# Ordering waits for buffers reused across slots in a five-engine pipelined four-layer kernel (per-subject linear, gated experts, adapter with layer norm, attention)

A Trainium2 kernel in raw Bass, reviewed for correctness before it was run.

## The reference

~~~python
import numpy as np
import jax
import jax.numpy as jnp
def _softmax(x, axis=-1):
    return jax.nn.softmax(x, axis=axis)
def _gelu(x):
    return jax.nn.gelu(x, approximate=True)
def _silu(x):
    return jax.nn.silu(x)
def _sigmoid(x):
    return jax.nn.sigmoid(x)
def _layernorm(x, axis=-1, eps=1e-05):
    m = jnp.mean(x, axis=axis, keepdims=True)
    v = jnp.var(x, axis=axis, keepdims=True)
    return (x - m) / jnp.sqrt(v + eps)
def _scatter_add(tgt, idx, src, axis=0):
    return tgt.at[idx].add(src)
def _segment_sum(src, seg, n):
    return jax.ops.segment_sum(src, seg, n)
kernel_name = 'mk_cond_resid_d4_seqx_r8_7d1d31'
def setup_inputs(seed: int=0):
    np.random.seed(seed)
    _w = jnp.asarray
    def _rec_inputs():
        import jax
        import jax.numpy as jnp
        _rk = jax.random.key(seed)
        x = -0.0003929 + 0.9999 * jax.random.normal(jax.random.fold_in(_rk, 1), (32, 128, 128), jnp.float32)
        _lenS = 128 - jax.random.randint(jax.random.fold_in(_rk, 7), (32,), 0, max(1, 128 // 4) + 1, jnp.int32)
        _lenS2 = 128 - jax.random.randint(jax.random.fold_in(_rk, 8), (32,), 0, max(1, 128 // 4) + 1, jnp.int32)
        itok_B_0_7 = jax.random.randint(jax.random.fold_in(_rk, 11), (32,), 0, 8, jnp.int32)
        itok_B_0_2 = jax.random.randint(jax.random.fold_in(_rk, 12), (32,), 0, 3, jnp.int32)
        itok_B_0_6 = jax.random.randint(jax.random.fold_in(_rk, 13), (32,), 0, 7, jnp.int32)
        fside_BxSxS_0 = 4.13588e-05 + 0.999923 * jax.random.normal(jax.random.fold_in(_rk, 14), (32, 128, 128), jnp.float32)
        itok_B_0_5 = jax.random.randint(jax.random.fold_in(_rk, 15), (32,), 0, 6, jnp.int32)
        return (x, itok_B_0_7, itok_B_0_2, itok_B_0_6, fside_BxSxS_0, itok_B_0_5)
    x, itok_B_0_7, itok_B_0_2, itok_B_0_6, fside_BxSxS_0, itok_B_0_5 = _rec_inputs()
    def _L0_cond_setup():
        import jax, jax.numpy as jnp
        import numpy as np
        S, O, H = (8, 128, 128)
        B, N = (32, 64)
        key = jax.random.key(seed)
        k1, k2, k3, k4 = jax.random.split(key, 4)
        x = jax.random.normal(k1, (B, N, H), dtype=jnp.float32)
        subject_id = jax.random.randint(k2, (B,), 0, S)
        wbound = jnp.sqrt(2.0 / 6.0) * jnp.sqrt(3.0 / H)
        weight = jax.random.uniform(k3, (S, O, H), minval=-wbound, maxval=wbound, dtype=jnp.float32)
        bbound = 1.0 / jnp.sqrt(H)
        bias = jax.random.uniform(k4, (S, O), minval=-bbound, maxval=bbound, dtype=jnp.float32)
        return {'x': x, 'subject_id': subject_id, 'weight': weight, 'bias': bias}
    _L0_cond_all = _L0_cond_setup()
    _L0_cond_in = {k: v for k, v in _L0_cond_all.items() if k in ('weight', 'bias')}
    del _L0_cond_all
    def _L1_cond_setup():
        import jax, jax.numpy as jnp
        import numpy as np
        B, S, D, F, E = (8, 256, 128, 512, 5)
        def _dense(x, wi_, wo_):
            return jax.nn.relu(x @ wi_) @ wo_
        key = jax.random.key(seed)
        ks = jax.random.split(key, 9)
        sc = 0.02
        return {'hidden_states': jax.random.normal(ks[0], (B, S, D), jnp.float32), 'type_label': jax.random.randint(ks[1], (B,), 0, E, jnp.int32), 'wi': jax.random.normal(ks[2], (E, D, F), jnp.float32) * sc, 'wo': jax.random.normal(ks[3], (E, F, D), jnp.float32) * sc, 'swi': jax.random.normal(ks[4], (2, D, F), jnp.float32) * sc, 'swo': jax.random.normal(ks[5], (2, F, D), jnp.float32) * sc, 'g1': jax.random.normal(ks[6], (3 * D, D), jnp.float32) * sc, 'g2': jax.random.normal(ks[7], (D, 3), jnp.float32) * sc}
    _L1_cond_all = _L1_cond_setup()
    _L1_cond_in = {k: v for k, v in _L1_cond_all.items() if k in ('wi', 'wo', 'swi', 'swo', 'g1', 'g2')}
    del _L1_cond_all
    def _L2_cond_setup():
        import jax, jax.numpy as jnp
        import numpy as np
        N_PROFILES = 8
        HIDDEN = 128
        BOTTLENECK = 128
        EPS = 1e-05
        key = jax.random.key(seed)
        ks = jax.random.split(key, 8)
        B, S, H, K, P = (16, 256, HIDDEN, BOTTLENECK, N_PROFILES)
        down_w = jax.random.normal(ks[0], (P, H, K), dtype=jnp.float32) * (1.0 / np.sqrt(H))
        down_b = jax.random.normal(ks[1], (P, K), dtype=jnp.float32) * 0.01
        up_w = jax.random.normal(ks[2], (P, K, H), dtype=jnp.float32) * (1.0 / np.sqrt(K))
        up_b = jax.random.normal(ks[3], (P, H), dtype=jnp.float32) * 0.01
        ln_g = jnp.ones((P, H), dtype=jnp.float32)
        ln_b = jnp.zeros((P, H), dtype=jnp.float32)
        hidden = jax.random.normal(ks[4], (B, S, H), dtype=jnp.float32)
        profile_ids = jax.random.randint(ks[5], (B,), 0, P)
        return {'hidden': hidden, 'profile_ids': profile_ids, 'down_w': down_w, 'down_b': down_b, 'up_w': up_w, 'up_b': up_b, 'ln_g': ln_g, 'ln_b': ln_b}
    _L2_cond_all = _L2_cond_setup()
    _L2_cond_in = {k: v for k, v in _L2_cond_all.items() if k in ('down_w', 'down_b', 'up_w', 'up_b', 'ln_g', 'ln_b')}
    del _L2_cond_all
    def _L3_cond_setup():
        import jax, jax.numpy as jnp
        import numpy as np
        B, S, D = (8, 128, 128)
        NUM_STAGES = 6
        key = jax.random.key(seed)
        k1, k2, k3, k4, k5 = jax.random.split(key, 5)
        return {'query': jax.random.normal(k1, (B, S, D), dtype=jnp.float32), 'key': jax.random.normal(k2, (B, S, D), dtype=jnp.float32), 'value': jax.random.normal(k3, (B, S, D), dtype=jnp.float32), 'braak_embed': jax.random.normal(k4, (NUM_STAGES, D), dtype=jnp.float32), 'braak_stages': jax.random.randint(k5, (B,), 0, NUM_STAGES, dtype=jnp.int64)}
    _L3_cond_all = _L3_cond_setup()
    _L3_cond_in = {k: v for k, v in _L3_cond_all.items() if k in ('braak_embed',)}
    del _L3_cond_all
    return {'x': x, 'itok_B_0_7': itok_B_0_7, 'itok_B_0_2': itok_B_0_2, 'itok_B_0_6': itok_B_0_6, 'fside_BxSxS_0': fside_BxSxS_0, 'itok_B_0_5': itok_B_0_5, 'L0_cond_weight': _L0_cond_in['weight'], 'L0_cond_bias': _L0_cond_in['bias'], 'L1_cond_wi': _L1_cond_in['wi'], 'L1_cond_wo': _L1_cond_in['wo'], 'L1_cond_swi': _L1_cond_in['swi'], 'L1_cond_swo': _L1_cond_in['swo'], 'L1_cond_g1': _L1_cond_in['g1'], 'L1_cond_g2': _L1_cond_in['g2'], 'L2_cond_down_w': _L2_cond_in['down_w'], 'L2_cond_down_b': _L2_cond_in['down_b'], 'L2_cond_up_w': _L2_cond_in['up_w'], 'L2_cond_up_b': _L2_cond_in['up_b'], 'L2_cond_ln_g': _L2_cond_in['ln_g'], 'L2_cond_ln_b': _L2_cond_in['ln_b'], 'L3_cond_braak_embed': _L3_cond_in['braak_embed']}
def reference(x, itok_B_0_7, itok_B_0_2, itok_B_0_6, fside_BxSxS_0, itok_B_0_5, L0_cond_weight, L0_cond_bias, L1_cond_wi, L1_cond_wo, L1_cond_swi, L1_cond_swo, L1_cond_g1, L1_cond_g2, L2_cond_down_w, L2_cond_down_b, L2_cond_up_w, L2_cond_up_b, L2_cond_ln_g, L2_cond_ln_b, L3_cond_braak_embed):
    import jax
    import jax.numpy as jnp
    def _L0_cond_ref(x, subject_id, weight, bias):
        import jax, jax.numpy as jnp
        import numpy as np
        S, O, H = (8, 128, 128)
        B, N = (32, 64)
        W = weight[subject_id]
        b = bias[subject_id]
        y = jnp.einsum('bnh,boh->bno', x, W) + b[:, None, :]
        return y
    def _L1_cond_ref(hidden_states, type_label, wi, wo, swi, swo, g1, g2):
        import jax, jax.numpy as jnp
        import numpy as np
        B, S, D, F, E = (8, 256, 128, 512, 5)
        def _dense(x, wi_, wo_):
            return jax.nn.relu(x @ wi_) @ wo_
        x = hidden_states
        s0 = _dense(x, swi[0], swo[0])
        s1 = _dense(x, swi[1], swo[1])
        wi_sel = wi[type_label]
        wo_sel = wo[type_label]
        h = jax.nn.relu(jnp.einsum('bsd,bdf->bsf', x, wi_sel))
        eo = jnp.einsum('bsf,bfd->bsd', h, wo_sel)
        gate_in = jnp.concatenate([eo[:, 0], s0[:, 0], s1[:, 0]], axis=-1)
        w = jax.nn.softmax(jax.nn.relu(gate_in @ g1) @ g2, axis=-1)
        w = w[:, :, None, None]
        return eo * w[:, 0] + s0 * w[:, 1] + s1 * w[:, 2]
    def _L2_cond_ref(hidden, profile_ids, down_w, down_b, up_w, up_b, ln_g, ln_b):
        import jax, jax.numpy as jnp
        import numpy as np
        N_PROFILES = 8
        HIDDEN = 128
        BOTTLENECK = 128
        EPS = 1e-05
        Wd = down_w[profile_ids]
        bd = down_b[profile_ids][:, None]
        Wu = up_w[profile_ids]
        bu = up_b[profile_ids][:, None]
        g = ln_g[profile_ids][:, None]
        b = ln_b[profile_ids][:, None]
        z = jax.nn.relu(jnp.einsum('bsh,bhk->bsk', hidden, Wd) + bd)
        y = hidden + jnp.einsum('bsk,bkh->bsh', z, Wu) + bu
        mu = jnp.mean(y, axis=-1, keepdims=True)
        var = jnp.mean(jnp.square(y - mu), axis=-1, keepdims=True)
        return (y - mu) * jax.lax.rsqrt(var + EPS) * g + b
    def _L3_cond_ref(query, key, value, braak_embed, braak_stages):
        import jax, jax.numpy as jnp
        import numpy as np
        B, S, D = (8, 128, 128)
        NUM_STAGES = 6
        bias = braak_embed[braak_stages][..., None]
        q = query + bias
        attn = jnp.einsum('bsd,btd->bst', q, key)
        attn = jax.nn.softmax(attn, axis=-1)
        return jnp.einsum('bst,btd->bsd', attn, value)
    x = x + _L0_cond_ref(x, itok_B_0_7, L0_cond_weight, L0_cond_bias)
    x = x + _L1_cond_ref(x, itok_B_0_2, L1_cond_wi, L1_cond_wo, L1_cond_swi, L1_cond_swo, L1_cond_g1, L1_cond_g2)
    x = x + _L2_cond_ref(x, itok_B_0_6, L2_cond_down_w, L2_cond_down_b, L2_cond_up_w, L2_cond_up_b, L2_cond_ln_g, L2_cond_ln_b)
    x = x + _L3_cond_ref(x, fside_BxSxS_0, fside_BxSxS_0, L3_cond_braak_embed, itok_B_0_5)
    return x
_drawn_inputs = setup_inputs
def setup_inputs(seed=0):
    import zlib
    import numpy as np
    out = dict(_drawn_inputs(seed))
    spreads = {'L2_cond_ln_g': (1.0, 0.2), 'L2_cond_ln_b': (0.0, 0.1)}
    factors = {'L1_cond_g1': 8.0, 'L1_cond_g2': 8.0, 'L2_cond_down_b': 8.0, 'L2_cond_up_b': 8.0}
    for name, (base, spread) in spreads.items():
        noise = np.random.default_rng([zlib.crc32(name.encode()), seed]).standard_normal(out[name].shape)
        drawn = base * np.exp(spread * noise) if base else spread * noise
        out[name] = jnp.asarray(drawn.astype(out[name].dtype))
    for name, factor in factors.items():
        out[name] = (out[name] * factor).astype(out[name].dtype)
    return out
~~~

## The kernel before

This version failed with a data race:

~~~text
RaceCondition: Single-core race (core 0)
WRITE(x1T) without proper synchronization with prior op READ(x1T) which is DVE instruction #45, but this WRITE is only synchronized with DVE instructions through #44.
Prior Instruction I-2861 : DVE TensorScalarPtr wait:S[acc_ready]>=3 out=[dt.float32@x2T_set:[[512, 128], [1, 128]]] in=[dt.float32@acc_sb_set+1024:[[3072, 128], [1, 128]], dt.float32@gate_set:[[12, 128], [1, 1]], dt.float32@x1T_set:[[1024, 128], [1, 128]]] op0=AluOpType.mult reverse0=False op1=AluOpType.add reverse1=False apply_transpose=False is_tensor_scalar_addr=False is_scalar_tensor_tensor=True is_tensor_tensor_scan=False negate_second_output=False 
Current Instruction I-2869 : DVE TensorScalarPtr wait:S[b0_sel_ready]>=3 out=[dt.float32@x1T_set:[[1024, 128], [1, 128]]] in=[dt.float32@misc0_set:[[512, 128], [1, 128]], dt.float32@b0_sel_set:[[4, 128], [1, 1]], dt.float32@xT_set:[[512, 128], [1, 128]]] op0=AluOpType.add reverse0=False op1=AluOpType.add reverse1=False apply_transpose=False is_tensor_scalar_addr=False is_scalar_tensor_tensor=True is_tensor_tensor_scan=False negate_second_output=False 
~~~

~~~python
from contextlib import ExitStack
import concourse.bass as bass
from concourse import mybir
F32 = mybir.dt.float32
F32R = mybir.dt.float32r
I32 = mybir.dt.int32
ALU = mybir.AluOpType
ACT = mybir.ActivationFunctionType
AX = mybir.AxisListType
GB = 4
UNITS = 12
NSH = 8
EPS = 1e-5
RSQRT_MAGIC = float(0x5F3759DF)
NEWTON = 3
LN_STEPS = 3 + 3 * NEWTON
WRAP_FIRST, WRAP_LAST = 2, 7
def after(eng, sem, count):
    if isinstance(count, int) and count <= 0:
        return
    eng.wait_ge(sem, count)
class Slot:
    def __init__(self, i, p, h, prep, mlp, prev, attn):
        self.i, self.p, self.h = i, p, h
        self.prep = prep
        self.mlp = mlp
        self.prev = prev
        self.attn = attn
def run_slots(eng, body, before_slot=None):
    for i, flags in ((-1, (1, 0, 0, 0)), (0, (1, 1, 0, 0)), (1, (1, 1, 1, 0))):
        if before_slot:
            before_slot(i)
        body(Slot(i, i % 2, i // 2, *flags))
    with eng.Fori(WRAP_FIRST // 2, (WRAP_LAST + 1) // 2) as pair:
        for p in range(2):
            body(Slot(pair * 2 + p, p, pair, 1, 1, 1, 1))
    body(Slot(8, 0, 4, 0, 0, 1, 1))
    body(Slot(9, 1, 4, 0, 0, 0, 1))
def build(nc, x, id7, id2, id6, side, id5, w0, b0, wi, wo, swi, swo, g1, g2,
          down_w, down_b, up_w, up_b, ln_g, ln_b, embed, out):
    B, N, D = x.shape
    E, _, F = wi.shape
    P0, P2, P3 = w0.shape[0], down_w.shape[0], embed.shape[0]
    FC = F // D
    W = GB * N
    NG = B // GB
    RAW = F + FC * D
    assert N == D == 128 and W == 512 and FC == 4 and NG == 8
    with ExitStack() as ctx:
        def sb(name, shape, dt=F32):
            return ctx.enter_context(nc.sbuf_tensor(name, shape, dt))
        def sem(name):
            return ctx.enter_context(nc.semaphore(name))
        shared = sb("shared", [128, 2, 2, RAW], F32R)
        experts = sb("experts", [128, E, 2, RAW], F32R)
        w0_table = sb("w0_table", [128, P0, 128])
        ln_table = sb("ln_table", [128, 3, P2, 128])
        columns = sb("columns", [128, 3, B])
        g1_sb = sb("g1_sb", [128, 3, 128])
        g2_sb = sb("g2_sb", [128, 3])
        ident = sb("ident", [128, 128])
        ones = sb("ones", [128, 128])
        ids = sb("ids", [1, 4, B], I32)
        stage = sb("stage", [128, 2, RAW])
        w0_raw = sb("w0_raw", [128, P0, 128])
        ids_rows = sb("ids_rows", [P0, 3, B], I32)
        row_i = sb("row_i", [P0, 1], I32)
        row_f = sb("row_f", [P0, 1])
        onehot = sb("onehot", [P0, 3, B])
        bias_rows = sb("bias_rows", [P0, 3, 128])
        esel = sb("esel", [128, GB, 2, RAW], F32R)
        w0_sel = sb("w0_sel", [128, GB, 128])
        wd_sel = sb("wd_sel", [128, GB, 128])
        wu_sel = sb("wu_sel", [128, GB, 128])
        b0_sel = sb("b0_sel", [128, GB])
        bd_sel = sb("bd_sel", [128, GB])
        em_sel = sb("em_sel", [128, GB])
        xin = sb("xin", [128, 2, GB, 128])
        keys = sb("keys", [128, 2, GB, 128])
        xT = sb("xT", [128, W])
        x1T = sb("x1T", [128, 2, W])
        x1h = sb("x1h", [128, 2, W], F32R)
        x1l = sb("x1l", [128, 2, W], F32R)
        hid_hi = sb("hid_hi", [128, 4, W], F32R)
        hid_lo = sb("hid_lo", [128, 4, W], F32R)
        acc_sb = sb("acc_sb", [128, 2, 3, W])
        gprod = sb("gprod", [128, GB, 3])
        gmax = sb("gmax", [128, GB])
        gsub = sb("gsub", [128, GB, 3])
        gexp = sb("gexp", [128, GB, 3])
        gsum = sb("gsum", [128, GB])
        grec = sb("grec", [128, GB])
        gate = sb("gate", [128, GB, 3])
        x2T = sb("x2T", [128, W])
        x2n = sb("x2n", [128, W])
        x2b = sb("x2b", [128, W])
        zT = sb("zT", [128, W])
        y = sb("y", [128, W])
        stats = sb("stats", [128, GB, 6])
        meanvar = sb("meanvar", [128, GB, 2])
        var = sb("var", [128, GB])
        half = sb("half", [128, GB], I32)
        rstd = sb("rstd", [128, GB])
        nt = sb("nt", [128, 2, GB])
        yn = sb("yn", [128, W])
        yg = sb("yg", [128, W])
        x3 = sb("x3", [128, W])
        qT = sb("qT", [128, W])
        kT = sb("kT", [128, W])
        negmax = sb("negmax", [128, GB])
        probs = sb("probs", [128, W])
        psums = sb("psums", [128, GB])
        prec = sb("prec", [128, GB])
        pT = sb("pT", [128, W])
        o_sb = sb("o_sb", [128, W])
        hid_ps = [ctx.enter_context(nc.psum_tensor(f"hid_ps{n}", [128, W], F32)) for n in range(3)]
        acc_ps = [ctx.enter_context(nc.psum_tensor(f"acc_ps{n}", [128, W], F32)) for n in range(3)]
        misc = [ctx.enter_context(nc.psum_tensor(f"misc{n}", [128, W], F32)) for n in range(2)]
        ids_in = sem("ids_in")
        idrows_in = sem("idrows_in")
        w0_in = sem("w0_in")
        gates_in = sem("gates_in")
        lntab_in = sem("lntab_in")
        stage_in = [sem("stage_in0"), sem("stage_in1")]
        consts = sem("consts")
        w0t_done = sem("w0t_done")
        w0tab_ready = sem("w0tab_ready")
        rowf_ready = sem("rowf_ready")
        onehot_ready = sem("onehot_ready")
        cols_done = sem("cols_done")
        cols_ready = sem("cols_ready")
        tab_hi = sem("tab_hi")
        tab_lo = sem("tab_lo")
        x_in = [sem("x_in0"), sem("x_in1")]
        k_in = [sem("k_in0"), sem("k_in1")]
        w0_sel_in = sem("w0_sel_in")
        l2w_in = sem("l2w_in")
        esel_in = [sem(f"esel_in{b}") for b in range(GB)]
        stored = sem("stored")
        hid_done = sem("hid_done")
        out_done = sem("out_done")
        kt_done, xt_done, g1_done, x3t_done = sem("kt_done"), sem("xt_done"), sem("g1_done"), sem("x3t_done")
        g2_done, qk_done, l0_done, pt_done = sem("g2_done"), sem("qk_done"), sem("l0_done"), sem("pt_done")
        x2n_done, z_done, pv_done, y_done = sem("x2n_done"), sem("z_done"), sem("pv_done"), sem("y_done")
        hi_ready = sem("hi_ready")
        acc_ready = sem("acc_ready")
        kt_ready, xt_ready, qt_ready = sem("kt_ready"), sem("xt_ready"), sem("qt_ready")
        gexp_ready, probs_ready, x1h_ready = sem("gexp_ready"), sem("probs_ready"), sem("x1h_ready")
        pt_ready, x2n_ready, zt_ready = sem("pt_ready"), sem("x2n_ready"), sem("zt_ready")
        lo_ready = sem("lo_ready")
        gprod_ready, gmax_ready, gsub_ready = sem("gprod_ready"), sem("gmax_ready"), sem("gsub_ready")
        gate_steps, mixed = sem("gate_steps"), sem("mixed")
        negmax_ready, x1_ready, prec_ready = sem("negmax_ready"), sem("x1_ready"), sem("prec_ready")
        o_ready, y_ready = sem("o_ready"), sem("y_ready")
        stats_ready, meanvar_ready = sem("stats_ready"), sem("meanvar_ready")
        ln_steps, yn_ready = sem("ln_steps"), sem("yn_ready")
        b0_sel_ready, bd_sel_ready, em_sel_ready = sem("b0_sel_ready"), sem("bd_sel_ready"), sem("em_sel_ready")
        yg_steps, x3_ready = sem("yg_steps"), sem("x3_ready")
        x1l_ready, x2b_ready = sem("x1l_ready"), sem("x2b_ready")
        block = ctx.enter_context(nc.Block())
        def cols(t, b):
            return t[:, b * 128:(b + 1) * 128]
        TABLES = [(shared[:, e], swi[e], swo[e]) for e in range(2)] + \
                 [(experts[:, e], wi[e], wo[e]) for e in range(E)]
        @block.sync
        def _(sp):
            for n, t in enumerate((id7, id2, id6, id5)):
                sp.dma_start(ids[0:1, n, :], t.rearrange("(a b) -> a b", a=1)).then_inc(ids_in, 16)
            sp.dma_start(w0_raw[:, :, :], w0.rearrange("s o h -> o s h")).then_inc(w0_in, 16)
            def load_x(g, p):
                first = (g * GB) % B
                sp.dma_start(xin[:, p], x[bass.ds(first, GB)].rearrange("b n d -> n b d")).then_inc(x_in[p], 16)
            def load_w0(g):
                for b in range(GB):
                    who = sp.value_load(ids[0:1, 0, bass.ds((g * GB + b) % B, 1)], min_val=0, max_val=P0 - 1)
                    sp.dma_start(w0_sel[:, b, :], w0_table[:, bass.ds(who, 1), :]).then_inc(w0_sel_in, 16)
            def load_stage(n):
                if n >= 2:
                    sp.wait_ge(tab_lo, n - 1)
                sp.dma_start(stage[:, n % 2, 0:F], TABLES[n][1]).then_inc(stage_in[n % 2], 16)
                sp.dma_start(stage[:, n % 2, F:RAW].rearrange("p (c d) -> p c d", c=FC),
                             TABLES[n][2].rearrange("(c p) d -> p c d", p=128)).then_inc(stage_in[n % 2], 16)
            load_x(0, 0)
            for n, (t, rows) in enumerate(((id7, P0), (id6, P2), (id5, P3))):
                sp.dma_start(ids_rows[0:rows, n, :], t.partition_broadcast(rows)).then_inc(idrows_in, 16)
            for n, (t, rows) in enumerate(((b0, P0), (down_b, P2), (embed, P3))):
                sp.dma_start(bias_rows[0:rows, n, :], t).then_inc(idrows_in, 16)
            load_stage(0)
            load_stage(1)
            sp.wait_ge(ids_in, 64)
            sp.wait_ge(w0tab_ready, 2)
            load_w0(0)
            for n, t in enumerate((up_b, ln_g, ln_b)):
                sp.dma_start(ln_table[:, n], t.partition_broadcast(128)).then_inc(lntab_in, 16)
            sp.dma_start(g1_sb[:, :, :], g1.rearrange("(c p) j -> p c j", p=128)).then_inc(gates_in, 16)
            sp.dma_start(g2_sb[:, :], g2).then_inc(gates_in, 16)
            for n in range(2, 2 + E):
                load_stage(n)
            def slot(s):
                i, p, h = s.i, s.p, s.h
                if s.prev:
                    after(sp, y_done, i - 1)
                    for b in range(GB):
                        who = sp.value_load(ids[0:1, 2, bass.ds(i * GB - GB + b, 1)], min_val=0, max_val=P2 - 1)
                        sp.dma_start(wd_sel[:, b, :], down_w[bass.ds(who, 1)].rearrange("s h k -> (s h) k")).then_inc(l2w_in, 16)
                        sp.dma_start(wu_sel[:, b, :], up_w[bass.ds(who, 1)].rearrange("s k h -> (s k) h")).then_inc(l2w_in, 16)
                if s.mlp:
                    for b in range(GB):
                        after(sp, out_done, i * UNITS - GB + b + 1)
                        who = sp.value_load(ids[0:1, 1, bass.ds(i * GB + b, 1)], min_val=0, max_val=E - 1)
                        sp.dma_start(esel[:, b].rearrange("p t f -> p (t f)").bitcast(F32),
                                     experts[:, bass.ds(who, 1)].rearrange("p e t f -> p (e t f)").bitcast(F32)).then_inc(esel_in[b], 16)
                if s.prev:
                    after(sp, pv_done, i - 2)
                    sp.dma_start(keys[:, 1 - p], side[bass.ds(i * GB - GB, GB)].rearrange("b n d -> n b d")).then_inc(k_in[1 - p], 16)
                if s.prep:
                    after(sp, xt_done, i + 1)
                    load_x(i + 2, p)
                    after(sp, l0_done, i + 2)
                    load_w0(i + 2)
                if s.attn:
                    after(sp, o_ready, i - 1)
                    sp.dma_start(out[bass.ds(i * GB - 2 * GB, GB)].rearrange("b n d -> n b d"),
                                 o_sb[:, :].rearrange("n (b d) -> n b d", b=GB)).then_inc(stored, 16)
            def tables_first(i):
                if i == 0:
                    sp.wait_ge(tab_lo, 2 + E)
            run_slots(sp, slot, tables_first)
            sp.wait_ge(x_in[0], 16 * (NG // 2 + 1))
            sp.wait_ge(x_in[1], 16 * (NG // 2 + 1))
            sp.wait_ge(w0_sel_in, 16 * GB * (NG + 2))
            sp.wait_ge(stored, 16 * NG)
        @block.tensor
        def _(pe):
            def transposes(bank, src, done):
                for b in range(GB):
                    mm = pe.transpose(cols(bank, b), src(b), ident[:, :])
                mm.then_inc(done, 1)
            pe.wait_ge(consts, 3)
            pe.wait_ge(w0_in, 16)
            for half_ in range(2):
                transposes(misc[half_], lambda b: w0_raw[:, half_ * GB + b, :], w0t_done)
            pe.wait_ge(idrows_in, 96)
            pe.wait_ge(onehot_ready, 1)
            for n, rows in enumerate((P0, P2, P3)):
                mm = pe.matmul(hid_ps[0][:, n * B:(n + 1) * B], bias_rows[0:rows, n, :], onehot[0:rows, n, :],
                               start=True, stop=True)
            mm.then_inc(cols_done, 1)
            pe.wait_ge(w0tab_ready, 2)
            def hidden(k, s):
                i, p = s.i, s.p
                bank = hid_ps[k % 3]
                if k == 0:
                    pe.wait_ge(x1h_ready, i + 1)
                    pe.wait_ge(x1l_ready, i + 1)
                    if isinstance(i, int) and i == 0:
                        pe.wait_ge(cols_ready, 1)
                after(pe, lo_ready, i * UNITS + k - 2)
                if k < NSH:
                    e, c = k // FC, k % FC
                    if isinstance(i, int) and i == 0 and c == 0:
                        pe.wait_ge(tab_lo, e + 1)
                    w_hi, w_lo = cols(shared[:, e, 0], c), cols(shared[:, e, 1], c)
                    pe.matmul(bank[:, :], w_hi, x1h[:, p], start=True, stop=False)
                    pe.matmul(bank[:, :], w_lo, x1h[:, p], start=False, stop=False)
                    mm = pe.matmul(bank[:, :], w_hi, x1l[:, p], start=False, stop=True)
                else:
                    b = k - NSH
                    pe.wait_ge(esel_in[b], i * 16 + 16)
                    xh, xl = cols(x1h[:, p], b), cols(x1l[:, p], b)
                    for c in range(FC):
                        w_hi, w_lo = cols(esel[:, b, 0], c), cols(esel[:, b, 1], c)
                        pe.matmul(cols(bank, c), w_hi, xh, start=True, stop=False)
                        pe.matmul(cols(bank, c), w_lo, xh, start=False, stop=False)
                        mm = pe.matmul(cols(bank, c), w_hi, xl, start=False, stop=True)
                mm.then_inc(hid_done, 1)
            def output(k, i):
                pe.wait_ge(lo_ready, i * UNITS + k + 1)
                h_hi, h_lo = hid_hi[:, k % 4], hid_lo[:, k % 4]
                if k < NSH:
                    e, c = k // FC, k % FC
                    if c == 0:
                        after(pe, acc_ready, i * 3 - 2 + e)
                    w_hi, w_lo = cols(shared[:, e, 0], FC + c), cols(shared[:, e, 1], FC + c)
                    pe.matmul(acc_ps[e][:, :], w_hi, h_hi, start=(c == 0), stop=False)
                    pe.matmul(acc_ps[e][:, :], w_lo, h_hi, start=False, stop=False)
                    mm = pe.matmul(acc_ps[e][:, :], w_hi, h_lo, start=False, stop=(c == FC - 1))
                else:
                    b = k - NSH
                    if b == 0:
                        after(pe, acc_ready, i * 3)
                    o = cols(acc_ps[2], b)
                    for c in range(FC):
                        w_hi, w_lo = cols(esel[:, b, 0], FC + c), cols(esel[:, b, 1], FC + c)
                        pe.matmul(o, w_hi, cols(h_hi, c), start=(c == 0), stop=False)
                        pe.matmul(o, w_lo, cols(h_hi, c), start=False, stop=False)
                        mm = pe.matmul(o, w_hi, cols(h_lo, c), start=False, stop=(c == FC - 1))
                mm.then_inc(out_done, 1)
            def piece(t, s):
                i, p, h = s.i, s.p, s.h
                bank = misc[t % 2]
                if t == 0 and s.attn:
                    pe.wait_ge(k_in[p], h * 16)
                    after(pe, o_ready, i - 2)
                    transposes(bank, lambda b: keys[:, p, b, :], kt_done)
                if t == 1 and s.prep:
                    pe.wait_ge(x_in[1 - p], (h + 1 + p) * 16)
                    after(pe, y_ready, i - 1)
                    transposes(bank, lambda b: xin[:, 1 - p, b, :], xt_done)
                if t == 2 and s.prev:
                    if isinstance(i, int) and i == 1:
                        pe.wait_ge(gates_in, 32)
                    pe.wait_ge(acc_ready, i * 3)
                    after(pe, kt_ready, i - 2 + 1)
                    for n, a in enumerate((2, 0, 1)):
                        tok0 = acc_sb[:, 1 - p, a].rearrange("d (b n) -> d b n", b=GB)[:, :, 0]
                        mm = pe.matmul(bank[:, 0:GB], g1_sb[:, n, :], tok0, start=(n == 0), stop=(n == 2))
                    mm.then_inc(g1_done, 1)
                if t == 3 and s.attn:
                    pe.wait_ge(x3_ready, i - 1)
                    after(pe, xt_ready, i + 2) if s.prep else None
                    transposes(bank, lambda b: cols(x3, b), x3t_done)
                if t == 4 and s.prev:
                    pe.wait_ge(gprod_ready, i)
                    mm = pe.matmul(bank[:, 0:GB * 3], ones[:, :], gprod[:, :, :].rearrange("j b k -> j (b k)"),
                                   start=True, stop=True)
                    mm.then_inc(g2_done, 1)
                if t == 5 and s.attn:
                    pe.wait_ge(qt_ready, i - 1)
                    pe.wait_ge(kt_ready, i - 1)
                    for b in range(GB):
                        mm = pe.matmul(cols(bank, b), cols(qT, b), cols(kT, b), start=True, stop=True)
                    mm.then_inc(qk_done, 1)
                if t == 6 and s.prep:
                    pe.wait_ge(xt_ready, i + 2)
                    pe.wait_ge(w0_sel_in, (i + 2) * (16 * GB))
                    if s.prev:
                        pe.wait_ge(gsub_ready, i)
                    for b in range(GB):
                        mm = pe.matmul(cols(bank, b), w0_sel[:, b, :], cols(xT, b), start=True, stop=True)
                    mm.then_inc(l0_done, 1)
                if t == 7 and s.attn:
                    pe.wait_ge(probs_ready, i - 1)
                    transposes(bank, lambda b: cols(probs, b), pt_done)
                if t == 8 and s.prev:
                    pe.wait_ge(mixed, i * 3)
                    if s.prep:
                        pe.wait_ge(x1_ready, i + 2)
                    transposes(bank, lambda b: cols(x2T, b), x2n_done)
                if t == 9 and s.prev:
                    pe.wait_ge(l2w_in, i * (32 * GB))
                    if s.attn:
                        pe.wait_ge(pt_ready, i - 1)
                    for b in range(GB):
                        mm = pe.matmul(cols(bank, b), wd_sel[:, b, :], cols(x2T, b), start=True, stop=True)
                    mm.then_inc(z_done, 1)
                if t == 10 and s.attn:
                    pe.wait_ge(pt_ready, i - 1)
                    if s.prev:
                        pe.wait_ge(x2n_ready, i)
                    for b in range(GB):
                        mm = pe.matmul(cols(bank, b), cols(pT, b), keys[:, p, b, :], start=True, stop=True)
                    mm.then_inc(pv_done, 1)
                if t == 11 and s.prev:
                    pe.wait_ge(zt_ready, i)
                    for b in range(GB):
                        mm = pe.matmul(cols(bank, b), cols(zT, b), wu_sel[:, b, :], start=True, stop=True)
                    mm.then_inc(y_done, 1)
            def slot(s):
                for t in range(UNITS):
                    if s.mlp:
                        hidden(t, s)
                    if t >= 2 and s.mlp:
                        output(t - 2, s.i)
                    if t < 2 and s.prev:
                        output(t + UNITS - 2, s.i - 1)
                    piece(t, s)
            run_slots(pe, slot)
        @block.scalar
        def _(act):
            for half_ in range(2):
                act.wait_ge(w0t_done, half_ + 1)
                act.activation(w0_table[:, half_ * GB:(half_ + 1) * GB, :].rearrange("p s o -> p (s o)"),
                               misc[half_][:, :], ACT.Copy).then_inc(w0tab_ready, 1)
            def table_hi(n):
                act.wait_ge(stage_in[n % 2], 32 * (n // 2 + 1))
                act.activation(TABLES[n][0][:, 0], stage[:, n % 2], ACT.Copy).then_inc(tab_hi, 1)
            def setup(i):
                if i == -1:
                    table_hi(0)
                    table_hi(1)
                if i == 0:
                    for n in range(2, 2 + E):
                        table_hi(n)
            def slot(s):
                i, p = s.i, s.p
                def relu_hi(k):
                    act.wait_ge(hid_done, i * UNITS + k + 1)
                    after(act, out_done, i * UNITS + k - 3)
                    act.activation(hid_hi[:, k % 4], hid_ps[k % 3][:, :], ACT.Relu).then_inc(hi_ready, 1)
                def acc_out(a, g, q):
                    act.wait_ge(out_done, g * UNITS + (FC, 2 * FC, UNITS)[a])
                    if a == 0:
                        after(act, mixed, g * 3 - 3)
                    act.activation(acc_sb[:, q, a], acc_ps[a][:, :], ACT.Copy).then_inc(acc_ready, 1)
                for t in range(UNITS):
                    if s.mlp:
                        relu_hi(t)
                    if t == 0 and s.attn:
                        act.wait_ge(kt_done, i - 1)
                        after(act, qk_done, i - 2)
                        act.activation(kT[:, :], misc[0][:, :], ACT.Copy).then_inc(kt_ready, 1)
                    if t == 1 and s.prev:
                        acc_out(2, i - 1, 1 - p)
                    if t == 1 and s.prep:
                        act.wait_ge(xt_done, i + 2)
                        after(act, x1_ready, i + 1)
                        act.activation(xT[:, :], misc[1][:, :], ACT.Copy).then_inc(xt_ready, 1)
                    if t == 3 and s.attn:
                        act.wait_ge(x3t_done, i - 1)
                        act.wait_ge(em_sel_ready, i - 1)
                        for b in range(GB):
                            op = act.activation(cols(qT, b), cols(misc[1], b), ACT.Identity, bias=em_sel[:, b:b + 1])
                        op.then_inc(qt_ready, 1)
                    if t == 5 and s.prev:
                        act.wait_ge(gsub_ready, i)
                        act.activation(gexp[:, :, :], gsub[:, :, :], ACT.Exp).then_inc(gexp_ready, 1)
                    if t == 5 and s.mlp:
                        acc_out(0, i, p)
                    if t == 6 and s.attn:
                        act.wait_ge(negmax_ready, i - 1)
                        for b in range(GB):
                            op = act.activation(cols(probs, b), cols(misc[1], b), ACT.Exp, bias=negmax[:, b:b + 1],
                                                accum_out=psums[:, b:b + 1])
                        op.then_inc(probs_ready, 1)
                    if t == 7 and s.prep:
                        act.wait_ge(x1_ready, i + 2)
                        act.activation(x1h[:, 1 - p], x1T[:, 1 - p], ACT.Copy).then_inc(x1h_ready, 1)
                    if t == 7 and s.attn:
                        act.wait_ge(pt_done, i - 1)
                        act.activation(pT[:, :], misc[1][:, :], ACT.Copy).then_inc(pt_ready, 1)
                    if t == 8 and s.prev:
                        act.wait_ge(x2n_done, i)
                        after(act, x3_ready, i - 1)
                        act.activation(x2n[:, :], misc[0][:, :], ACT.Copy).then_inc(x2n_ready, 1)
                    if t == 9 and s.mlp:
                        acc_out(1, i, p)
                    if t == 9 and s.prev:
                        act.wait_ge(z_done, i)
                        act.wait_ge(bd_sel_ready, i)
                        after(act, y_done, i - 1)
                        for b in range(GB):
                            op = act.activation(cols(zT, b), cols(misc[1], b), ACT.Relu, bias=bd_sel[:, b:b + 1])
                        op.then_inc(zt_ready, 1)
            run_slots(act, slot, setup)
        @block.vector
        def _(dve):
            dve.wait_ge(consts, 4)
            dve.tensor_copy(row_f[:, :], row_i[:, :]).then_inc(rowf_ready, 1)
            dve.wait_ge(rowf_ready, 1)
            dve.wait_ge(idrows_in, 96)
            for n, rows in enumerate((P0, P2, P3)):
                op = dve.tensor_scalar(onehot[0:rows, n, :], ids_rows[0:rows, n, :], row_f[0:rows, :], None, ALU.is_equal)
            op.then_inc(onehot_ready, 1)
            dve.wait_ge(cols_done, 1)
            dve.tensor_copy(columns[:, :, :].rearrange("p n b -> p (n b)"), hid_ps[0][:, 0:3 * B]).then_inc(cols_ready, 1)
            def table_lo(n):
                dve.wait_ge(tab_hi, n + 1)
                dve.tensor_tensor(TABLES[n][0][:, 1], stage[:, n % 2], TABLES[n][0][:, 0].bitcast(F32),
                                  ALU.subtract).then_inc(tab_lo, 1)
            def setup(i):
                if i == -1:
                    table_lo(0)
                    table_lo(1)
                if i == 0:
                    for n in range(2, 2 + E):
                        table_lo(n)
            def per_batch(a):
                return a.unsqueeze(2).broadcast_to([128, GB, 3])
            def ln_rstd(g):
                n = [0]
                def chained(op):
                    op.then_inc(ln_steps, 1)
                    n[0] += 1
                    dve.wait_ge(ln_steps, g * LN_STEPS + n[0])
                dve.wait_ge(meanvar_ready, g + 1)
                chained(dve.tensor_scalar(var[:, :], meanvar[:, :, 1], EPS, None, ALU.add))
                chained(dve.tensor_scalar(half[:, :], var[:, :].bitcast(I32), 1, None, ALU.arith_shift_right))
                chained(dve.tensor_scalar(rstd[:, :].bitcast(I32), half[:, :], -1.0, RSQRT_MAGIC, ALU.mult, ALU.add))
                for _ in range(NEWTON):
                    chained(dve.tensor_tensor(nt[:, 0], rstd[:, :], rstd[:, :], ALU.mult))
                    chained(dve.scalar_tensor_tensor(out=nt[:, 1], in0=nt[:, 0], scalar=-0.5, in1=var[:, :],
                                                     op0=ALU.mult, op1=ALU.mult))
                    chained(dve.scalar_tensor_tensor(out=rstd[:, :], in0=nt[:, 1], scalar=1.5, in1=rstd[:, :],
                                                     op0=ALU.add, op1=ALU.mult))
            def slot(s):
                i, p = s.i, s.p
                def relu_lo(k):
                    dve.wait_ge(hi_ready, i * UNITS + k + 1)
                    dve.scalar_tensor_tensor(out=hid_lo[:, k % 4], in0=hid_ps[k % 3][:, :], scalar=0.0,
                                             in1=hid_hi[:, k % 4].bitcast(F32), op0=ALU.max, op1=ALU.subtract).then_inc(lo_ready, 1)
                def mix(n):
                    src = x1T[:, 1 - p] if n == 0 else x2T[:, :]
                    for b in range(GB):
                        op = dve.scalar_tensor_tensor(out=cols(x2T, b), in0=cols(acc_sb[:, 1 - p, (2, 0, 1)[n]], b),
                                                      scalar=gate[:, b, n:n + 1], in1=cols(src, b), op0=ALU.mult, op1=ALU.add)
                    op.then_inc(mixed, 1)
                if s.attn:
                    dve.wait_ge(stats_ready, i - 1)
                for t in range(UNITS):
                    if s.mlp:
                        relu_lo(t)
                    if t == 0 and s.attn:
                        for b in range(GB):
                            op = dve.bn_aggr(meanvar[:, b, :], stats[:, b, :])
                        op.then_inc(meanvar_ready, 1)
                        ln_rstd(i - 2)
                    if t == 1 and s.attn:
                        after(dve, x3_ready, i - 2)
                        for b in range(GB):
                            op = dve.tensor_scalar(cols(yn, b), cols(y, b), meanvar[:, b, 0:1], rstd[:, b:b + 1],
                                                   ALU.subtract, ALU.mult)
                        op.then_inc(yn_ready, 1)
                    if t == 2 and s.prev:
                        dve.wait_ge(g1_done, i)
                        after(dve, g2_done, i - 1)
                        dve.scalar_tensor_tensor(out=gprod[:, :, :], in0=per_batch(misc[0][:, 0:GB]), scalar=0.0,
                                                 in1=g2_sb[:, :].unsqueeze(1).broadcast_to([128, GB, 3]),
                                                 op0=ALU.max, op1=ALU.mult).then_inc(gprod_ready, 1)
                    if t == 4 and s.prev:
                        dve.wait_ge(g2_done, i)
                        logits = misc[0][:, 0:GB * 3].rearrange("p (b k) -> p b k", b=GB)
                        dve.tensor_reduce(gmax[:, :], logits, AX.X, ALU.max).then_inc(gmax_ready, 1)
                        dve.wait_ge(gmax_ready, i)
                        dve.tensor_tensor(gsub[:, :, :], logits, per_batch(gmax[:, :]), ALU.subtract).then_inc(gsub_ready, 1)
                    if t == 5 and s.attn:
                        dve.wait_ge(qk_done, i - 1)
                        dve.tensor_reduce(negmax[:, :], misc[1][:, :].rearrange("p (b n) -> p b n", b=GB), AX.X, ALU.max,
                                          negate=True).then_inc(negmax_ready, 1)
                    if t == 5 and s.prev:
                        dve.wait_ge(gexp_ready, i)
                        dve.tensor_reduce(gsum[:, :], gexp[:, :, :], AX.X, ALU.add).then_inc(gate_steps, 1)
                        dve.wait_ge(gate_steps, i * 3 - 2)
                        dve.reciprocal(grec[:, :], gsum[:, :]).then_inc(gate_steps, 1)
                        dve.wait_ge(gate_steps, i * 3 - 1)
                        dve.tensor_tensor(gate[:, :, :], gexp[:, :, :], per_batch(grec[:, :]), ALU.mult).then_inc(gate_steps, 1)
                        dve.wait_ge(gate_steps, i * 3)
                        dve.wait_ge(acc_ready, i * 3)
                        after(dve, z_done, i - 1)
                        mix(0)
                    if t == 6 and s.prep:
                        dve.wait_ge(l0_done, i + 2)
                        dve.wait_ge(b0_sel_ready, i + 2)
                        for b in range(GB):
                            op = dve.scalar_tensor_tensor(out=cols(x1T[:, 1 - p], b), in0=cols(misc[0], b),
                                                          scalar=b0_sel[:, b:b + 1], in1=cols(xT, b), op0=ALU.add, op1=ALU.add)
                        op.then_inc(x1_ready, 1)
                    if t == 6 and s.prev:
                        dve.wait_ge(mixed, i * 3 - 2)
                        mix(1)
                    if t == 7 and s.prev:
                        dve.wait_ge(mixed, i * 3 - 1)
                        mix(2)
                    if t == 7 and s.attn:
                        dve.wait_ge(probs_ready, i - 1)
                        dve.reciprocal(prec[:, :], psums[:, :]).then_inc(prec_ready, 1)
                    if t == 10 and s.attn:
                        dve.wait_ge(pv_done, i - 1)
                        dve.wait_ge(prec_ready, i - 1)
                        after(dve, stored, i * 16 - 32)
                        for b in range(GB):
                            op = dve.scalar_tensor_tensor(out=cols(o_sb, b), in0=cols(misc[0], b), scalar=prec[:, b:b + 1],
                                                          in1=cols(x3, b), op0=ALU.mult, op1=ALU.add)
                        op.then_inc(o_ready, 1)
                    if t == 11 and s.prev:
                        dve.wait_ge(y_done, i)
                        dve.wait_ge(x2b_ready, i)
                        dve.tensor_tensor(y[:, :], misc[1][:, :], x2b[:, :], ALU.add).then_inc(y_ready, 1)
                        dve.wait_ge(y_ready, i)
                        for b in range(GB):
                            op = dve.bn_stats(stats[:, b, :], cols(y, b))
                        op.then_inc(stats_ready, 1)
            run_slots(dve, slot, setup)
        @block.gpsimd
        def _(pool):
            pool.memset(ones[:, :], 1.0).then_inc(consts, 1)
            pool.memset(ident[:, :], 0.0).then_inc(consts, 1)
            pool.wait_ge(consts, 2)
            pool.affine_select(out=ident[:, :], in_=ident[:, :], compare_op=ALU.not_equal, fill=1.0,
                               base=0, pattern=[[-1, 128]], channel_multiplier=1).then_inc(consts, 1)
            pool.iota(row_i[:, :], [[0, 1]], base=0, channel_multiplier=1).then_inc(consts, 1)
            pool.wait_ge(cols_ready, 1)
            pool.wait_ge(ids_in, 64)
            pool.wait_ge(lntab_in, 48)
            def ln_row(n, g, b):
                who = pool.value_load(ids[0:1, 2, bass.ds(g * GB + b, 1)], min_val=0, max_val=P2 - 1)
                return [ln_table[:, m, bass.ds(who, 1), :].rearrange("p s d -> p (s d)") for m in n]
            def slot(s):
                i, p = s.i, s.p
                if s.attn:
                    after(pool, qt_ready, i - 2)
                    pool.tensor_copy(em_sel[:, :], columns[:, 2, bass.ds(i * GB - 2 * GB, GB)]).then_inc(em_sel_ready, 1)
                if s.prep:
                    after(pool, x1_ready, i + 1)
                    pool.tensor_copy(b0_sel[:, :], columns[:, 0, bass.ds((i * GB + GB) % B, GB)]).then_inc(b0_sel_ready, 1)
                if s.prev:
                    after(pool, zt_ready, i - 1)
                    pool.tensor_copy(bd_sel[:, :], columns[:, 1, bass.ds(i * GB - GB, GB)]).then_inc(bd_sel_ready, 1)
                if s.attn:
                    rows = [ln_row((1, 2), i - 2, b) for b in range(GB)]
                    pool.wait_ge(yn_ready, i - 1)
                    after(pool, o_ready, i - 2)
                    for b in range(GB):
                        op = pool.tensor_tensor(cols(yg, b), cols(yn, b), rows[b][0], ALU.mult)
                    op.then_inc(yg_steps, 1)
                    pool.wait_ge(yg_steps, i * 2 - 3)
                    for b in range(GB):
                        op = pool.tensor_tensor(cols(yg, b), cols(yg, b), rows[b][1], ALU.add)
                    op.then_inc(yg_steps, 1)
                    pool.wait_ge(yg_steps, i * 2 - 2)
                    pool.tensor_tensor(x3[:, :], yg[:, :], x2n[:, :], ALU.add).then_inc(x3_ready, 1)
                if s.prep:
                    pool.wait_ge(x1h_ready, i + 2)
                    pool.tensor_tensor(x1l[:, 1 - p], x1T[:, 1 - p], x1h[:, 1 - p].bitcast(F32),
                                       ALU.subtract).then_inc(x1l_ready, 1)
                if s.prev:
                    rows = [ln_row((0,), i - 1, b) for b in range(GB)]
                    pool.wait_ge(x2n_ready, i)
                    after(pool, y_ready, i - 1)
                    for b in range(GB):
                        op = pool.tensor_tensor(cols(x2b, b), cols(x2n, b), rows[b][0], ALU.add)
                    op.then_inc(x2b_ready, 1)
            run_slots(pool, slot)
_INS = ["x", "itok_B_0_7", "itok_B_0_2", "itok_B_0_6", "fside_BxSxS_0", "itok_B_0_5",
        "L0_cond_weight", "L0_cond_bias", "L1_cond_wi", "L1_cond_wo", "L1_cond_swi", "L1_cond_swo",
        "L1_cond_g1", "L1_cond_g2", "L2_cond_down_w", "L2_cond_down_b", "L2_cond_up_w", "L2_cond_up_b",
        "L2_cond_ln_g", "L2_cond_ln_b", "L3_cond_braak_embed"]
def kernel(**inputs):
    import numpy as _np
    import concourse.bacc as _bacc
    from concourse import mybir as _mybir
    from concourse.bass_utils import run_bass_kernel_spmd as _run
    nc = _bacc.Bacc("TRN2", target_bir_lowering=False, num_devices=1)
    arrays, args = {}, []
    for name in _INS:
        a = _np.ascontiguousarray(inputs[name])
        arrays[f"in_{name}_dram"] = a
        args.append(nc.dram_tensor(f"in_{name}_dram", a.shape, _mybir.dt.from_np(a.dtype), kind="ExternalInput").ap())
    shape = inputs["x"].shape
    args.append(nc.dram_tensor("out_0_dram", shape, _mybir.dt.float32, kind="ExternalOutput").ap())
    build(nc, *args)
    r = _run(nc, [arrays], core_ids=[0])
    return r.results[0]["out_0_dram"]
~~~

## The change

The kernel streams eight groups of four batches through four conditional residual layers. Eleven software-pipelined slots overlap the preparation of one group, the MLP of a second, the gate and adapter of a third and the attention of a fourth. This revision orders the remaining reuses of on-chip buffers. ScalarE waits for the reciprocal of the old softmax sums before it writes new ones. VectorE waits for its own first mix before it overwrites `x1T`, and for its layer-norm readers before it overwrites `y` and `stats`.

~~~diff
--- before.py
+++ after.py
@@ -428,8 +428,9 @@
                     if t == 5 and s.mlp:
                         acc_out(0, i, p)
                     if t == 6 and s.attn:
                         act.wait_ge(negmax_ready, i - 1)
+                        after(act, prec_ready, i - 2)
                         for b in range(GB):
                             op = act.activation(cols(probs, b), cols(misc[1], b), ACT.Exp, bias=negmax[:, b:b + 1],
                                                 accum_out=psums[:, b:b + 1])
                         op.then_inc(probs_ready, 1)
@@ -548,8 +549,10 @@
                         dve.wait_ge(acc_ready, i * 3)
                         after(dve, z_done, i - 1)
                         mix(0)
                     if t == 6 and s.prep:
+                        if s.prev:
+                            dve.wait_ge(mixed, i * 3 - 2)
                         dve.wait_ge(l0_done, i + 2)
                         dve.wait_ge(b0_sel_ready, i + 2)
                         for b in range(GB):
                             op = dve.scalar_tensor_tensor(out=cols(x1T[:, 1 - p], b), in0=cols(misc[0], b),
@@ -574,10 +577,12 @@
                         op.then_inc(o_ready, 1)
                     if t == 11 and s.prev:
                         dve.wait_ge(y_done, i)
                         dve.wait_ge(x2b_ready, i)
+                        after(dve, yn_ready, i - 1)
                         dve.tensor_tensor(y[:, :], misc[1][:, :], x2b[:, :], ALU.add).then_inc(y_ready, 1)
                         dve.wait_ge(y_ready, i)
+                        after(dve, meanvar_ready, i - 1)
                         for b in range(GB):
                             op = dve.bn_stats(stats[:, b, :], cols(y, b))
                         op.then_inc(stats_ready, 1)
             run_slots(dve, slot, setup)
~~~

## The check

The check is the build for the chip, then a run in the instruction-level simulator with its race detector on. The run must end, and the outputs must be finite and agree with the reference within bounds. The ways it can end:

A. it passes
B. a data race: two accesses to the same memory (SBUF, PSUM or DRAM) that nothing orders, a PSUM bank conflict among them
C. a semaphore race: a wait that different increments can meet, or an increment or clear that is not ordered with a wait and can change what the wait sees
D. deadlock or hang: instructions wait on each other for ever, whether the build finds the cycle, the simulator stops, or the run times out
E. NaN or inf turns up in an output or on the way
F. wrong values: finite, but they differ from the reference by more than the check allows
G. a read of memory that was never written or still holds another tile's data, or an access out of bounds
H. the build refuses the kernel: no space, an operand or instruction that the hardware rules do not allow, or a check of the builder such as low-precision accumulation
I. the chip stops the program with an error

## The review, before the run

**The reported race.** In slot i, `mix(0)` reads `x1T[:, 1 - p]` and the t=6 block then overwrites that half with group i+1. `mixed` holds 3(i-1) before the slot and 3i-2 after `mix(0)`, so `dve.wait_ge(mixed, i * 3 - 2)` covers all four reads. It sits under `s.prev`, which is exactly when a mix exists. The other readers of that half are `x1h` and `x1l` from slot i-2. PE waited for both at `hidden(0)` of slot i-1, so `l0_done` carries them to VectorE.

**VectorE against itself.** The detector counts completed DVE instructions as a prefix. `dve.wait_ge(stats_ready, i - 1)` at the start of each attention slot covers everything from the previous slot. Inside a slot:
- `ln_steps` advances 12 per group and matches `LN_STEPS`.
- `gate_steps` and `mixed` advance 3 each.
- `y` is written after `after(dve, yn_ready, i - 1)`.
- `stats` is written after `meanvar_ready`.

**The other added wait.** `after(act, prec_ready, i - 2)` is met by slot i-1, t=7. At i=2 it is a wait for 0. It cannot block.

**PSUM.** Three hid, three acc and two misc banks make eight.
- hid bank k%3 is released by `lo_ready >= 12i+k-2`.
- acc banks are released by 3i-2, 3i-1 and 3i.
- misc[0] runs kt, g1, g2, l0, x2n, pv; misc[1] runs xt, x3t, qk, pt, z, y. Each write waits for the last reader, directly or through a later semaphore. In slots 8 and 9, with no prep, x3t is covered because `x3_ready` follows `yn_ready`, which follows the earlier `y` add.
- Accumulation groups that share a bank finish one after another, so a `start` does not spoil an open sum.

**SBUF reuse.** `hid_hi`/`hid_lo` (depth 4), `acc_sb` (`mixed >= 3g-3`), `xT`, `kT`, `qT`, `probs`, `pT`, `x2n`, `x2b`, `yg`, `x3` and `o_sb` each have an ordering path from last reader to next writer.

**DMA counts.** `x_in` ends at 5·16 per buffer, `w0_sel_in` at 10·64 and `stored` at 8·16, equal to the final waits. `l2w_in` advances 128 per slot and is gated by `y_done`. `k_in[1]` reaches 64 before slot 9. No later DMA can satisfy an earlier wait.

**Deadlock.** One full slot traced over t=0..11 has every wait met by an earlier step or the same step. Slots 8 and 9 drain.

**Values.** These agree with the reference:
- the layer-0 weight transpose and bias;
- the expert order `(2, 0, 1)` against the concatenation;
- gate softmax and mixing;
- adapter orientation, population variance, and three Newton steps.

**The attention bias does not agree.** The reference has `bias = braak_embed[braak_stages][..., None]`, shape [B, 128, 1]. Added to a [B, S, D] query, its 128 entries line up with S. So q[s,d] = x3[s,d] + e[s], and the score gains e[s]·Σ_d k[t,d].

In the kernel, `x3` has the token on partitions: `y` comes from lhsT `zT` [k,n] and rhs `wu_sel` [k,h]. Piece 3 transposes it to [d, n]. ScalarE then runs `act.activation(cols(qT, b), cols(misc[1], b), ACT.Identity, bias=em_sel[:, b:b + 1])`. An activation bias of this form holds one value per partition (the Trainium skill, "ScalarE: Activation LUTs"), and the partition here is d. `em_sel` is a slice of `columns[:, 2, ...]`, with entry j of the embedding on partition j.

The kernel therefore forms x3[s,d] + e[d], and the score gains Σ_d e[d]·k[t,d], the same for every s. Because S = D = 128, no shape check objects.

With e and k near unit normal, both terms have a spread of about 11 (√128). That rivals the query-key scores, which spread a few tens. The softmax is nearly one-hot, so many rows choose another key and the output moves by order one. Nothing later compensates.

The line deserving least trust is the `qT` activation. The remaining doubt is an unordered pair in the loop slots that the detector would report first.

A 3%, B 11%, C 1%, D 2%, E 1%, F 80%, G 1%, H 1%, I 0%

Forecast: F

## The result

The version gave wrong values.

~~~text
output 0 (32, 128, 128): relative error 4.064e-01 (under 2e-2 is asked for); farthest at (4, 20, 126): -7.758700847625732 for -0.725600004196167
~~~

## The repair

A later version passed the same check. Against the failing version:

~~~diff
--- before.py
+++ after.py
@@ -105,6 +105,7 @@
         yn = sb("yn", [128, W])
         yg = sb("yg", [128, W])
         x3 = sb("x3", [128, W])
+        xq = sb("xq", [128, W])
         qT = sb("qT", [128, W])
         kT = sb("kT", [128, W])
         negmax = sb("negmax", [128, GB])
@@ -155,7 +156,7 @@
         stats_ready, meanvar_ready = sem("stats_ready"), sem("meanvar_ready")
         ln_steps, yn_ready = sem("ln_steps"), sem("yn_ready")
         b0_sel_ready, bd_sel_ready, em_sel_ready = sem("b0_sel_ready"), sem("bd_sel_ready"), sem("em_sel_ready")
-        yg_steps, x3_ready = sem("yg_steps"), sem("x3_ready")
+        yg_steps, x3_ready, xq_ready = sem("yg_steps"), sem("x3_ready"), sem("xq_ready")
         x1l_ready, x2b_ready = sem("x1l_ready"), sem("x2b_ready")
         block = ctx.enter_context(nc.Block())
         def cols(t, b):
@@ -317,9 +318,9 @@
                         mm = pe.matmul(bank[:, 0:GB], g1_sb[:, n, :], tok0, start=(n == 0), stop=(n == 2))
                     mm.then_inc(g1_done, 1)
                 if t == 3 and s.attn:
-                    pe.wait_ge(x3_ready, i - 1)
+                    pe.wait_ge(xq_ready, i - 1)
                     after(pe, xt_ready, i + 2) if s.prep else None
-                    transposes(bank, lambda b: cols(x3, b), x3t_done)
+                    transposes(bank, lambda b: cols(xq, b), x3t_done)
                 if t == 4 and s.prev:
                     pe.wait_ge(gprod_ready, i)
                     mm = pe.matmul(bank[:, 0:GB * 3], ones[:, :], gprod[:, :, :].rearrange("j b k -> j (b k)"),
@@ -418,10 +419,7 @@
                         act.activation(xT[:, :], misc[1][:, :], ACT.Copy).then_inc(xt_ready, 1)
                     if t == 3 and s.attn:
                         act.wait_ge(x3t_done, i - 1)
-                        act.wait_ge(em_sel_ready, i - 1)
-                        for b in range(GB):
-                            op = act.activation(cols(qT, b), cols(misc[1], b), ACT.Identity, bias=em_sel[:, b:b + 1])
-                        op.then_inc(qt_ready, 1)
+                        act.activation(qT[:, :], misc[1][:, :], ACT.Copy).then_inc(qt_ready, 1)
                     if t == 5 and s.prev:
                         act.wait_ge(gsub_ready, i)
                         act.activation(gexp[:, :, :], gsub[:, :, :], ACT.Exp).then_inc(gexp_ready, 1)
@@ -603,7 +601,7 @@
             def slot(s):
                 i, p = s.i, s.p
                 if s.attn:
-                    after(pool, qt_ready, i - 2)
+                    after(pool, xq_ready, i - 2)
                     pool.tensor_copy(em_sel[:, :], columns[:, 2, bass.ds(i * GB - 2 * GB, GB)]).then_inc(em_sel_ready, 1)
                 if s.prep:
                     after(pool, x1_ready, i + 1)
@@ -624,6 +622,11 @@
                     op.then_inc(yg_steps, 1)
                     pool.wait_ge(yg_steps, i * 2 - 2)
                     pool.tensor_tensor(x3[:, :], yg[:, :], x2n[:, :], ALU.add).then_inc(x3_ready, 1)
+                    pool.wait_ge(x3_ready, i - 1)
+                    pool.wait_ge(em_sel_ready, i - 1)
+                    after(pool, x3t_done, i - 2)
+                    pool.tensor_tensor(xq[:, :].rearrange("n (b d) -> n b d", b=GB), x3[:, :].rearrange("n (b d) -> n b d", b=GB),
+                                       em_sel[:, :].unsqueeze(2).broadcast_to([128, GB, 128]), ALU.add).then_inc(xq_ready, 1)
                 if s.prep:
                     pool.wait_ge(x1h_ready, i + 2)
                     pool.tensor_tensor(x1l[:, 1 - p], x1T[:, 1 - p], x1h[:, 1 - p].bitcast(F32),
~~~

## Which parts matter

Each of these was run through the same check:

- the repair without its part at lines 606 to 606 (from `after(pool, qt_ready, i - 2)`) of the failing version: passed the check
- the repair without its part at lines 421 to 424 (from `act.wait_ge(em_sel_ready, i - 1)`) of the failing version: gave wrong values ("output 0 (32, 128, 128): relative error 3.545e-01 (under 2e-2 is asked for); farthest at (8, 69, 47): -4.909042835235596 for 0.9918268918991089")
- the repair without its part at lines 627 to 627 (from `if s.prep:`) of the failing version: deadlocked ("DeadlockException: Deadlock detected! / simulate(): machine quiescent with 10 timeline(s) still parked — deadlock: /   core 0 I-1761: parked on SemWait { wait: SyncWait { sync_type: semaphore, id: 172, ant_name: Some("xq_ready"), wait_mode: sem_ge_reg, wait_value: None, wait_reg: Some("PE_tmp_1669") }, receive_overhead_ns: 12 }")
- only the part of the repair at lines 108 to 108 (from `qT = sb("qT", [128, W])`) of the failing version: gave wrong values, as before
- only the part of the repair at lines 158 to 158 (from `yg_steps, x3_ready = sem("yg_steps"), sem("x3_ready")`) of the failing version: gave wrong values, as before
- only the part of the repair at lines 421 to 424 (from `act.wait_ge(em_sel_ready, i - 1)`) of the failing version: gave wrong values, as before

## Why

**The fault.** The reference takes `bias = braak_embed[braak_stages][..., None]`, which has shape [B, 128, 1]. In `q = query + bias` with a [B, S, D] query, its 128 entries line up with S. So q[s,d] = x3[s,d] + e[s].

The kernel adds the same numbers along the other axis:

- `columns` is the matmul of `bias_rows` with `onehot`, so entry j of the chosen embedding row sits on partition j. Pool copies four such columns into `em_sel`.
- `x3` has the token on partitions. PE transposes it with `transposes(bank, lambda b: cols(x3, b), x3t_done)`, so `misc[1]` has d on partitions.
- ScalarE then runs `op = act.activation(cols(qT, b), cols(misc[1], b), ACT.Identity, bias=em_sel[:, b:b + 1])`. One bias value per partition now means one per d, giving q[s,d] = x3[s,d] + e[d].

The score should gain e[s]·Σ_d k[t,d], but gains Σ_d e[d]·k[t,d], the same for every query s. The softmax then weights other keys. Since S = D = 128, every shape fits, nothing goes non-finite, and the only sign is the comparison: relative error 4.064e-01 against 2e-2.

**Not caused by the change under review.** The four added waits, on `prec_ready`, `mixed`, `yn_ready` and `meanvar_ready`, order buffer reuse and alter no arithmetic. The `qT` lines were already in the version that stopped on the `x1T` race. This run reached the value comparison, so the reported race no longer stopped it.

**What cures it.** Pool forms `xq` from `x3` and `em_sel[:, :].unsqueeze(2).broadcast_to([128, GB, 128])` while the token is still on partitions, so partition j is token j and e[s] lands where the reference puts it. PE transposes `xq` instead of `x3`, and ScalarE writes `qT` with a plain Copy. This corrects the formula itself. `x3` stays without the bias for the residual add into `o_sb`.

**What the runs of parts decide.**

- Without the ScalarE part, e[s] and e[d] are both added: wrong, 3.545e-01. The old bias has to go.
- With only the ScalarE part, no bias is added at all: still wrong. The new bias has to come in.
- Without the Pool part, the run deadlocks. The one waiter that the message prints, of 10 parked, is PE's piece 3, `pe.wait_ge(xq_ready, i - 1)`. Its only increment would come from Pool's omitted `tensor_tensor`, after `x3` in the same slot. The first attention slot is i = 2, which asks for 1 while the count stays at 0.
- Without the change at line 606, the check passes. Keeping `after(pool, qt_ready, i - 2)` is safe, because `qt_ready` follows `x3t_done`, which follows `xq_ready`. That line has nothing to do with the fault.
- The buffer part alone and the semaphore part alone change nothing. They only declare what the rest uses.

**Not settled.** PE's switch to `xq` was not run by itself. Nor were the separate waits inside the Pool part, on `x3_ready`, `em_sel_ready` and `x3t_done`. By reading, they order Pool's own read after write and the reuse of `xq`. No run shows how many rows changed their dominant key.

## On a chip

Yes. The kernel computes a different formula from the reference, so a chip would return the same kind of finite wrong output, and this fault by itself would raise no error. This rests on the code and the reference, and on the skill page "ScalarE: Activation LUTs", which describes a [128,1] bias as a per-partition operand; no chip run is shown.

## The review in hindsight

The review forecast F and named the cause. The deciding step was to work out the shape of the reference's bias, "Added to a [B, S, D] query, its 128 entries line up with S", and then to follow the kernel's partition axis from `x3` through piece 3 to the `qT` activation. It also saw why nothing in the build would object: S = D = 128. The repair changes that activation and moves the addition to the token layout, as this reading implies.

Its finding that the added waits order their buffers fits the run, which got as far as comparing values. The list of SBUF buffers said to have an ordering path was stated without quoting a wait for each and left out `em_sel`. The run reported no race there. The estimate of the score spreads is arithmetic that no run printed, but the size of the error agrees with its claim of a change of order one.

## What to carry to other kernels

When a reference adds a vector after `[..., None]`, write out the broadcast shape and name the axis that the vector follows, then name what the partition holds at the instruction that adds it. A per-partition bias applied after a transpose belongs to the other axis, and where the two dims are equal no shape check will tell. When a race fix lets a kernel reach its value comparison for the first time, check the untouched arithmetic against the reference too, not only the new waits.
